# A change to a kernel

A Trainium2 kernel in raw Bass. Each change is traced through the code before it is run; then its result is given, and at the end why.

## The inputs

The reference program's inputs, by name, type and shape:

~~~text
x: float32 [2, 1024, 256]
cond_1024: float32 [2, 256]
L0_cond_weight: float32 [1, 256, 256, 1]
L0_ffn_weight: float32 [256, 256]
L0_ffn_aux_weight1: float32 [256, 256]
L0_ffn_aux_weight2: float32 [256, 256]
L0_ffn_bias: float32 [256]
L1_cond_Wq1: float32 [256, 256]
L1_cond_bq1: float32 [256]
L1_cond_Wq2: float32 [256, 256]
L1_cond_bq2: float32 [256]
L1_cond_Wk1: float32 [256, 256]
L1_cond_bk1: float32 [256]
L1_cond_Wk2: float32 [256, 256]
L1_cond_bk2: float32 [256]
L1_cond_Wv: float32 [512, 256]
L1_cond_bv: float32 [256]
L1_cond_alpha: float32 []
L1_ffn_clip_x: float32 [1]
L1_ffn_clip_down: float32 [1]
L1_ffn_w_gate: float32 [704, 256]
L1_ffn_w_up: float32 [704, 256]
L1_ffn_w_down: float32 [256, 704]
~~~

## The kernel

This version passes the check below. Parts that the changes do not touch are left out, as marked.

~~~python
import math
from contextlib import ExitStack
import concourse.bass as bass
from concourse import mybir
P = 128
B, L, D, I = 2, 1024, 256, 704
DC = D // P
NQ = L // D
TOK = B * L
NT = TOK // P
TPB = L // P
HALF = 512
NH = TOK // HALF
NG = NH
IF = I // P
IREST = I - IF * P
IC = IF + 1
QMAX = 127.0
MAGIC = 1.5 * 2.0 ** 23
MIX_SCALE = 1.0 / math.sqrt(D)
ATT_SCALE = 1.0 / math.sqrt(D)
F32 = mybir.dt.float32
# ... lines 23 to 25 left out
ALU = mybir.AluOpType
ACT = mybir.ActivationFunctionType
X_AXIS = mybir.AxisListType.X
# ... lines 29 to 45 left out
def build_block(nc, x, cond, mix_w, l0_w, l0_a1, l0_a2, l0_bias, wq1, bq1, wq2, bq2, wk1, bk1, wk2, bk2,
# ... lines 47 to 49 left out
    def misc_reads(item):
        return sum(i[0] not in ("query", "value", "rank") for i in misc_order[:misc_at[item] + 1])
    units = [(i, tp * L) for tp in range(B) for i in range(IF)] + [(IF, 0)]
    NU = len(units)
    POOL_UNITS = [1, 3, 5, 7, 9]
    ROWS_FIRST = 4
    WARM0 = 30
    AHEAD = 1
    def units_upto(u, on_pool):
        return sum((v in POOL_UNITS) == on_pool for v in range(u + 1))
    def sums(u):
        return 3 if u == 0 else 2 * (u + 1)
    pieces = [(0, 0, "dve", "pool"), (0, 1, "act", "act"), (0, 2, "dve", "pool"), (0, 3, "dve", "pool"),
              (0, 4, "act", "act"), (0, IF, "dve", "dve"),
              (1, 0, "dve", "pool"), (1, 1, "act", "act"), (1, 2, "dve", "pool"), (1, 3, "dve", "pool"),
              (1, 4, "act", "pool"), (1, IF, "dve", "pool"),
              (2, 0, "dve", "pool"), (2, 1, "act", "act"), (2, 2, "dve", "pool"), (2, 3, "dve", "pool"),
              (2, 4, "act", "pool"),
              (3, 0, "dve", "pool"), (3, 1, "act", "act"), (3, 2, "dve", "pool"), (3, 3, "dve", "pool"),
              (3, 4, "act", "act")]
    def rounded_upto(piece, engine):
        return sum(q[2] == engine for q in pieces[:pieces.index(piece) + 1])
    def widened_upto(piece, engine):
        return sum(q[3] == engine for q in pieces[:pieces.index(piece) + 1])
    with ExitStack() as ctx:
        def sb(name, shape, dt, scope=ctx):
            return scope.enter_context(nc.sbuf_tensor(name, shape, dt))
        def sem(name):
            return ctx.enter_context(nc.semaphore(name))
        ident = sb("ident", [P, P], F32)
# ... lines 80 to 87 left out
        VW = D + 2
# ... lines 89 to 94 left out
        downT = sb("downT", [P, IC, D], BF16)
        on_s = sb("on_s", [P, 2, D], F32)
# ... lines 97 to 99 left out
        hmax = sb("hmax", [P, NU], F32)
        wmax = sb("wmax", [P, 14], F32)
        wsc = sb("wsc", [P, 14], F32)
        winv = sb("winv", [P, 14], F32)
        gus = sb("gus", [P, 12], F32)
        spread = sb("spread", [P, P], F32)
        x1T = sb("x1T", [P, NH, DC, HALF], F32)
        with ExitStack() as scope:
            xn = sb("xn", [P, B, DC, NQ * D], F32, scope)
        with ExitStack() as scope:
            yst = sb("yst", [P, NH, DC, HALF], F32, scope)
        prob = sb("prob", [P, 2, L], F32)
        pth = sb("pth", [P, 2, TPB, P], F32R)
# ... lines 113 to 154 left out
            hq = sb("hq", [P, IF, TOK], BF16, scope)
            hqr = sb("hqr", [P, L], BF16, scope)
            xq = sb("xq", [P, DC, TOK], BF16, scope)
            xi = sb("xi", [P, DC, TOK], I8, scope)
            hi8 = sb("hi8", [P, IF, TOK], I8, scope)
            hir = sb("hir", [P, L], I8, scope)
            sil = sb("sil", [P, 4, L], F32, scope)
            upc = sb("upc", [P, 2, L], F32, scope)
        ps = ctx.enter_context(nc.psum_tensor("ps", [P, 8, HALF], F32))
        MISC = 7
        own_bank = {("out", NT - 1): 6, ("down", 0): 4, ("down", 1): 5, ("up", 1): 7}
        def attended(j):
            return ps[:, 6, (j % 2) * D:(j % 2 + 1) * D] if j < NT - 1 else ps[:, 3, 0:D]
        def probT_bank(j, a):
            return a + (4 if j < NT - 1 else 0)
        EARLY_V = 12
        AMAX_BANK, HMAX_BANK = 1, 5
# ... lines 172 to 182 left out
        def col(name, i=0, n=1):
            a = cs[name][0] + i
            return small[:, a:a + n]
        def flat(t):
            return t.rearrange("p a b -> p (a b)")
# ... lines 188 to 220 left out
        scales_ready = sem("scales_ready")
        ix_ready, xi_dve, xi_act = sem("ix_ready"), sem("xi_dve"), sem("xi_act")
        xq_dve, xq_act, xq_pool = sem("xq_dve"), sem("xq_act"), sem("xq_pool")
        gate_ps, up_ps, sil_ready, upc_ready = sem("gate_ps"), sem("up_ps"), sem("sil_ready"), sem("upc_ready")
        hid_dve, hid_pool = sem("hid_dve"), sem("hid_pool")
        hm_ready, hmT_ps, ih_ready = sem("hm_ready"), sem("hmT_ps"), sem("ih_ready")
        last_y_ready = sem("last_y_ready")
        rounded = {e: sem(f"rounded_{e}") for e in ("dve", "act")}
        hq_ready = {e: sem(f"hq_ready_{e}") for e in ("dve", "act", "pool")}
        yT_ps, yT_ready, y_ps, y_ready, stored = (sem("yT_ps"), sem("yT_ready"), sem("y_ps"), sem("y_ready"),
                                                  sem("stored"))
        def blocks(bank):
            return ps[:, bank, :].rearrange("p (c n) -> p c n", c=DC)
        def square(w):
            return w.rearrange("(c p) n -> p c n", p=P)
        def x_rows(b, c):
            return x[b].rearrange("(c p q) f -> c p (q f)", p=P, q=NQ)[c]
        def half(n):
            return slice((n % 2) * HALF, (n % 2 + 1) * HALF)
        def hidden(u):
            i, t = units[u]
            return hid[:, i, t:t + L] if i < IF else hidr[:]
        def piece_of(full, short, piece):
            n, i = piece[:2]
            s = slice(n * HALF, (n + 1) * HALF)
            return full[:, i, s] if i < IF else short[:, s]
        def x_piece(t, n, c):
            return t[:, c, n * HALF:(n + 1) * HALF]
        def multiplied(u):
            pool_has_it = u in POOL_UNITS
            return hid_pool if pool_has_it else hid_dve, units_upto(u, pool_has_it) + (not pool_has_it)
        block = ctx.enter_context(nc.Block())
        @block.sync
        def _(sp):
            sp.dma_start(wl[:], mix_w.rearrange("a (c p) n z -> p (a c) (n z)", p=P)).then_inc(ld_mix, 16)
            sp.dma_start(xn[:, 0, 0, :], x_rows(0, 0)).then_inc(ld_x[0][0], 16)
            sp.dma_start(a1[:], square(l0_a1)).then_inc(ld_a1, 16)
            sp.dma_start(wf[:], square(l0_w)).then_inc(ld_wf, 16)
            sp.dma_start(a2[:], square(l0_a2)).then_inc(ld_a2, 16)
            sp.dma_start(wq2s[:], square(wq2)).then_inc(ld_qk, 16)
            sp.dma_start(wk2s[:], square(wk2)).then_inc(ld_qk, 16)
            for c in range(DC):
                sp.dma_start(xn[:, 1, c, :], x_rows(1, c)).then_inc(ld_x[1][c], 16)
            sp.dma_start(wq1s[:], square(wq1)).then_inc(ld_q1, 16)
            sp.dma_start(wk1s[:], square(wk1)).then_inc(ld_q1, 16)
            sp.dma_start(wvf[:], wv.rearrange("(c p) n -> p c n", p=P)).then_inc(ld_v, 16)
            sp.wait_ge(g_ps, 1)
            sp.wait_ge(vec_ps, 1)
            for w, wn in ((w_gate, wgn), (w_up, wun)):
                sp.dma_start(wn[:, 0:IF, :], w[0:IF * P, :].rearrange("(c p) n -> p c n", p=P)).then_inc(ld_ffn, 16)
                for side in range(2):
                    sp.dma_start(wn[side * IREST:(side + 1) * IREST, IF, :], w[IF * P:I, :]).then_inc(ld_ffn, 16)
            sp.dma_start(wdn[:], w_down.rearrange("(c p) n -> p c n", p=P)).then_inc(ld_ffn, 16)
            for n in range(NH):
                b, q0 = n // 2, 2 * (n % 2)
                for oc in range(DC):
                    if n * DC + oc + 1 < NH * DC:
                        sp.wait_ge(y_ready, n * DC + oc + 1)
                    else:
                        sp.wait_ge(last_y_ready, 1)
                    sp.dma_start(out[b].rearrange("(c p q) f -> c p (q f)", p=P, q=NQ)[oc][:, q0 * D:(q0 + 2) * D],
                                 yst[:, n, oc, :]).then_inc(stored, 16)
            sp.wait_ge(stored, 16 * NH * DC)
        @block.scalar
        def _(act):
            act.dma_start(ybc[:], cond.partition_broadcast(P)).then_inc(ld_y, 16)
            act.dma_start(xn[:, 0, 1, :], x_rows(0, 1)).then_inc(ld_x[0][1], 16)
            act.wait_ge(ones_ready, 1)
            act.activation(col("junk"), ones[:, 0:1], ACT.Sqrt)
            def copy(dst, src, ready):
                act.activation(dst, src, ACT.Copy).then_inc(ready, 1)
            def row_norms():
                for k in range(0, B * DC, 2):
                    act.wait_ge(v_ready, k + 1)
                    act.activation(outT[:, 0, k * D:(k + 1) * D], wmix[:, k // DC, k % DC, :], ACT.Square,
                                   accum_out=col("ss", k)).then_inc(ss_ready, 1)
                act.wait_ge(s2_ready, 1)
                act.activation(col("rt", 0, 4), col("s2", 0, 4), ACT.Sqrt).then_inc(rt_ready, 1)
            def x_hi(b, c):
                act.wait_ge(ld_x[b][c], 16)
                copy(xh[:, b, c, :], xn[:, b, c, :], xh_ready)
            def mixT_hi(b):
                act.wait_ge(wT_ps, b + 1)
                copy(wTh[:, b], ps[:, 4 + b, :], wTh_ready)
            def mixed_hi(n):
                for c in range(DC):
                    act.wait_ge(ct_ps, n * DC + c + 1)
                    copy(cth[:, n % 2, c, :], ps[:, c, :], cth_ready)
            def layer0_out(n):
                for c in range(DC):
                    act.wait_ge(h_ps, n * DC + c + 1)
                    act.activation(x1T[:, n, c, :], ps[:, 2 + c, :], ACT.Tanh,
                                   bias=cols[:, C_BIAS + c:C_BIAS + c + 1]).then_inc(tanh_ready, 1)
                for c in range(DC):
                    act.wait_ge(x1T_ready, n * DC + c + 1)
                    copy(x1h[:, n // 2, c, half(n)], x1T[:, n, c, :], x1h_ready)
# ... lines 317 to 348 left out
            def query_hi(g, c, src):
                act.activation(xh[:, g // 2, c, half(g)], src, ACT.Identity, bias=col("ucol", c)).then_inc(qh_ready, 1)
            layer0_out(2)
            for c in range(DC):
# ... lines 353 to 355 left out
            def value_hi(v, bank):
                copy(vh[:, v, :], ps[:, bank, 0:D], vh_ready)
            def softmax(j):
                act.wait_ge(nb_ready, j + 1)
                if j >= 2:
                    act.wait_ge(t_ps, 2 * (j - 1))
                if j >= 4:
                    act.wait_ge(o_ready, j - 3)
                act.activation(prob[:, j % 2, :], ps[:, 2 * (j % 2):2 * (j % 2) + 2, :], ACT.Exp,
                               bias=col("nb", j % 2), scale=ATT_SCALE,
                               accum_out=col("ls", j % 4)).then_inc(p_ready, 1)
            def probT_hi(j):
                for a in range(2):
                    act.wait_ge(t_ps, 2 * j + a + 1)
                    if j >= 2:
                        act.wait_ge(o_ps, j - 1)
                    copy(pth[:, j % 2, a * 4:(a + 1) * 4, :], ps[:, probT_bank(j, a), :], pth_ready)
            def out_hi(j):
                act.wait_ge(misc_ps, misc_at[("out", j)] + 1)
                act.wait_ge(rcol_ready, DC)
                for c in range(DC):
                    ins = act.activation(outT[:, c, j * P:(j + 1) * P], ps[:, own_bank.get(("out", j), MISC), c * P:(c + 1) * P], ACT.Identity,
                                         bias=col("rcol", c * B + j // TPB))
                ins.then_inc(misc_used, 1)
# ... lines 380 to 426 left out
            act.wait_ge(scales_ready, 1)
            def silu(u, s=slice(0, L)):
                act.activation(sil[:, u % 4, s], flat(ps[:, 4 * (u % 2):4 * (u % 2) + 2, :])[:, s], ACT.Silu,
                               scale=gus[:, units[u][0]:units[u][0] + 1]).then_inc(sil_ready, 1)
            def up_copy(u):
                m, up_row = units_upto(u, True) - 1, IC + units[u][0]
                act.wait_ge(up_ps, sums(u))
                if m >= 2:
                    act.wait_ge(hid_pool, m - 1)
                act.activation(upc[:, m % 2, :], flat(ps[:, 4 * (u % 2) + 2:4 * (u % 2) + 4, :]), ACT.Copy,
                               scale=gus[:, up_row:up_row + 1]).then_inc(upc_ready, 1)
# ... lines 438 to 443 left out
                act.wait_ge(gate_ps, sums(u))
                if u >= 4:
                    act.wait_ge(*multiplied(u - 4))
                silu(u)
                if u - AHEAD in POOL_UNITS:
                    up_copy(u - AHEAD)
            def rows_out(n, ocs=range(DC)):
                for oc in ocs:
                    act.wait_ge(y_ps, n * DC + oc + 1)
                    copy(yst[:, n, oc, :], ps[:, 4 + 2 * (n % 2) + oc, :], y_ready)
            act.wait_ge(ih_ready, 1)
            for q in pieces:
                if q[2] == "act":
                    act.activation(piece_of(hi8, hir, q), piece_of(hid, hidr, q), ACT.Copy,
                                   scale=col("ih")).then_inc(rounded["act"], 1)
                if q[3] == "act":
                    act.wait_ge(rounded[q[2]], rounded_upto(q, q[2]))
                    copy(piece_of(hq, hqr, q), piece_of(hi8, hir, q), hq_ready["act"])
            for n in range(NH - 1):
                rows_out(n)
            rows_out(NH - 1, [0])
        @block.vector
        def _(dve):
            steps = [0]
            def link(ins):
                steps[0] += 1
                ins.then_inc(dve_step, 1)
                dve.wait_ge(dve_step, steps[0])
            def low(dst, src, hi, ready):
                dve.tensor_tensor(dst, src, hi.bitcast(F32), ALU.subtract).then_inc(ready, 1)
            dve.memset(ones[:], 1.0).then_inc(ones_ready, 1)
            dve.wait_ge(ld_y, 16)
# ... lines 476 to 485 left out
            dve.tensor_scalar(col("s2", 0, 4), col("ss", 0, 4), MIX_SCALE * MIX_SCALE, 1e-8, ALU.mult,
                              ALU.add).then_inc(s2_ready, 1)
            dve.wait_ge(rt_ready, 1)
            link(dve.reciprocal(col("r0", 0, 4), col("rt", 0, 4)))
# ... lines 490 to 494 left out
            for k in range(B * DC):
                w = wmix[:, k // DC, k % DC, :]
                dve.tensor_scalar(w, w, col("dn", k), None, ALU.mult).then_inc(w_ready, 1)
            dve.wait_ge(xh_ready, 2)
            low(xl[:, 0, 1, :], xn[:, 0, 1, :], xh[:, 0, 1, :], xl_ready)
# ... lines 500 to 505 left out
            def mixed_lo(n):
                for c in range(DC):
                    dve.wait_ge(cth_ready, n * DC + c + 1)
                    low(ctl[:, n % 2, c, :], ps[:, c, :], cth[:, n % 2, c, :], ctl_ready)
            def layer0_add(n):
                for c in range(DC):
                    dve.wait_ge(xT_ps, n * DC + c + 1)
                    dve.wait_ge(tanh_ready, n * DC + c + 1)
                    t = x1T[:, n, c, :]
                    dve.scalar_tensor_tensor(out=t, in0=ps[:, 4 + c, :], scalar=1.0, in1=t, op0=ALU.mult,
                                             op1=ALU.add, accum_out=col("xs", n * DC + c)).then_inc(x1T_ready, 1)
            mixed_lo(0)
            mixed_lo(1)
# ... lines 519 to 532 left out
            for c in range(DC):
                dve.scalar_tensor_tensor(out=col("prod", 2 * c, 2), in0=ps[:, 7, 8 + 2 * c:10 + 2 * c],
                                         scalar=cols[:, C_BK1 + c:C_BK1 + c + 1], in1=col("q1", 2 * c, 2),
                                         op0=ALU.add, op1=ALU.mult).then_inc(vec_ready, 1)
            dve.tensor_tensor(col("bb", 0, 2), cols[:, C_BQ2:C_BQ2 + 2], cols[:, C_BK2:C_BK2 + 2],
                              ALU.mult).then_inc(vec_ready, 1)
            mixed_lo(2)
            dve.wait_ge(a1dot_ps, 1)
            dve.tensor_scalar(col("za", 0, 2), ps[:, 7, 16:18], ATT_SCALE, None, ALU.mult).then_inc(za_ready, 1)
            dve.tensor_scalar(col("zn", 0, 2), ps[:, 7, 16:18], -ATT_SCALE, None, ALU.mult).then_inc(za_ready, 1)
            dve.tensor_copy(col("bb", 0, 2), ps[:, 7, 18:20]).then_inc(za_ready, 1)
            dve.wait_ge(za_ready, 3)
# ... lines 545 to 547 left out
            for c in range(DC):
                dve.tensor_scalar(wvh[:, c, D:VW], ones[:, 0:2], col("wbcol", c), None, ALU.mult).then_inc(wv_ready, 1)
            mixed_lo(3)
            dve.wait_ge(wv_ready, 4)
# ... lines 552 to 556 left out
            def broadcast_softmax():
                dve.wait_ge(ea_ready, B)
                link(dve.tensor_scalar(col("se", 0, 2), col("ea", 0, 2), float(L), None, ALU.mult))
                link(dve.reciprocal(col("re", 0, 2), col("se", 0, 2)))
                link(dve.tensor_tensor(col("re", 0, 2), col("re", 0, 2), col("ea", 0, 2), ALU.mult))
                dve.wait_ge(ld_scal, 48)
                link(dve.tensor_scalar(col("nap", 0, 2), col("re", 0, 2), scal[:, 0:1], -1.0, ALU.mult, ALU.mult))
                link(dve.tensor_scalar(col("coef", 0, 2), col("nap", 0, 2), float(L), 1.0, ALU.mult, ALU.add))
                dve.wait_ge(sige_ready, 1)
                link(dve.tensor_scalar(col("sg", 0, 2), col("ew", 0, 2), 1.0, None, ALU.add))
                link(dve.reciprocal(col("sg", 0, 2), col("sg", 0, 2)))
                link(dve.tensor_scalar(col("sg127", 0, 2), col("sg", 0, 2), 1.0 / QMAX, None, ALU.mult))
            def rank_one_vectors():
                xs = col("xs", 0, 8).rearrange("p (b h c) -> p b h c", b=B, h=2)
                link(dve.tensor_tensor(col("xsum", 0, 4).rearrange("p (b c) -> p b c", b=B), xs[:, :, 0, :],
                                       xs[:, :, 1, :], ALU.add))
                for b in range(B):
                    into = [col(v, 0, 4).rearrange("p (c b) -> p c b", b=B)[:, :, b] for v in ("vx", "vc")]
                    dve.tensor_scalar(into[0], col("xsum", b * DC, DC), col("nap", b), None,
                                      ALU.mult).then_inc(vxc_ready, 1)
                    dve.tensor_scalar(into[1], cols[:, C_COND + b * DC:C_COND + (b + 1) * DC], col("coef", b), None,
                                      ALU.mult).then_inc(vxc_ready, 1)
            def query_lo(g, c, src):
                dve.wait_ge(qh_ready, g * DC + c + 1)
                dve.scalar_tensor_tensor(out=xl[:, g // 2, c, half(g)], in0=src, scalar=col("ucol", c),
                                         in1=xh[:, g // 2, c, half(g)].bitcast(F32), op0=ALU.add,
                                         op1=ALU.subtract).then_inc(ql_ready, 1)
# ... lines 584 to 588 left out
            def value_lo(v, bank):
                dve.wait_ge(vh_ready, v + 1)
                dve.tensor_scalar(tcol[:, v:v + 1], ps[:, bank, D:D + 1], col("bb0"), None, ALU.add)
                low(vl[:, v, :], ps[:, bank, 0:D], vh[:, v, :], vl_ready)
            def row_max(j):
                dve.wait_ge(s_ps, j + 1)
                if j >= 2:
                    dve.wait_ge(p_ready, j - 1)
                link(dve.tensor_reduce(col("mx", j % 2), flat(ps[:, 2 * (j % 2):2 * (j % 2) + 2, :]), X_AXIS, ALU.max))
                link(dve.tensor_tensor(col("m2", j % 2), col("mx", j % 2), tcol[:, j:j + 1], ALU.add))
                dve.tensor_scalar(col("nb", j % 2), col("m2", j % 2), tcol[:, j:j + 1], -ATT_SCALE, ALU.subtract,
                                  ALU.mult).then_inc(nb_ready, 1)
            def probT_lo(j):
                for a in range(2):
                    dve.wait_ge(pth_ready, 2 * j + a + 1)
                    low(flat(ptl[:, j % 2, a * 4:(a + 1) * 4, :]), ps[:, probT_bank(j, a), :],
                        flat(pth[:, j % 2, a * 4:(a + 1) * 4, :]), ptl_ready)
            def attention_out(j):
                dve.wait_ge(p_ready, j + 1)
                link(dve.reciprocal(col("rl", j % 2), col("ls", j % 4)))
                dve.wait_ge(o_ps, j + 1)
                if j >= 2:
                    dve.wait_ge(misc_ps, misc_at[("out", j - 2)] + 1)
                dve.tensor_scalar(on_s[:, j % 2, :], attended(j), col("rl", j % 2), None,
                                  ALU.mult).then_inc(o_ready, 1)
            def out_max(j):
                dve.wait_ge(misc_used, misc_reads(("out", j)))
                dve.tensor_reduce(amax[:, j:j + 1], outT[:, :, j * P:(j + 1) * P], mybir.AxisListType.XY, ALU.max,
                                  apply_absolute_value=True).then_inc(am_ready, 1)
            def ffn_weight_scales(k, part):
                dve.wait_ge(ld_ffn, 16 * 7)
                wn, at_col, n = ((wgn, 0, IC // 2), (wun, IC, IC // 2), (wdn, 2 * IC, DC // 2))[k]
                s = slice(at_col + part * n, at_col + (part + 1) * n)
                link(dve.tensor_reduce(wmax[:, s], wn[:, part * n:(part + 1) * n, :], X_AXIS, ALU.max,
                                       apply_absolute_value=True))
                link(dve.tensor_scalar(wsc[:, s], wmax[:, s], 1.0 / QMAX, None, ALU.mult))
                dve.reciprocal(winv[:, s], wsc[:, s]).then_inc(winv_ready, 1)
            for v in range(EARLY_V):
                value_lo(v, 4 + (v + 2) % 4)
# ... lines 628 to 633 left out
            for c in range(DC):
                dve.scalar_tensor_tensor(out=col("rcol", c * B, B), in0=col("coef", 0, 2),
                                         scalar=cols[:, C_BV + c:C_BV + c + 1],
                                         in1=ps[:, MISC, 2 * c:2 * c + 2],
                                         op0=ALU.mult, op1=ALU.add).then_inc(rcol_ready, 1)
            row_max(1)
            for j in range(1, NT):
                items = [i for i in extra.get(j, []) if i[0] in ("query", "value")]
                def extra_lo(item):
                    dve.wait_ge(misc_ps, misc_at[item] + 1)
                    if item[0] == "query":
                        query_lo(item[1], item[2], ps[:, MISC, :])
                    else:
                        value_lo(item[1], MISC)
                if j in (2, EARLY_V):
                    dve.wait_ge(vl_ready, EARLY_V if j == 2 else NT)
                if j >= 2:
                    probT_lo(j - 2)
# ... lines 652 to 674 left out
            def x_round(n, c):
                dve.tensor_scalar(x_piece(xi, n, c), x_piece(outT, n, c), col("ix"), None,
                                  ALU.mult).then_inc(xi_dve, 1)
# ... lines 678 to 681 left out
            x_round(1, 1)
            dve.tensor_scalar(gus[:], wsc[:, 0:12], col("sx"), None, ALU.mult).then_inc(scales_ready, 1)
            for n in range(2, NH):
                for c in range(DC):
                    x_round(n, c)
            dve.wait_ge(scales_ready, 1)
            def multiply(u, s=slice(0, L)):
                i, k = units[u][0], u % 2
                dve.scalar_tensor_tensor(out=hidden(u)[:, s], in0=flat(ps[:, 4 * k + 2:4 * k + 4, :])[:, s],
                                         scalar=gus[:, IC + i:IC + i + 1], in1=sil[:, u % 4, s], op0=ALU.mult,
                                         op1=ALU.mult).then_inc(hid_dve, 1)
            def hidden_max(u):
                dve.tensor_reduce(hmax[:, u:u + 1], hidden(u), X_AXIS, ALU.max,
                                  apply_absolute_value=True).then_inc(hm_ready, 1)
            due = []
            for u in range(NU):
# ... lines 698 to 700 left out
                if u == 0:
                    for a in range(2):
                        dve.wait_ge(sil_ready, a + 1)
                        dve.wait_ge(up_ps, (1, sums(0))[a])
                        multiply(0, slice(a * HALF, (a + 1) * HALF))
                else:
                    dve.wait_ge(sil_ready, u + 2)
                    dve.wait_ge(up_ps, sums(u))
                    multiply(u)
# ... lines 710 to 713 left out
            for v in due:
                dve.wait_ge(*multiplied(v))
                hidden_max(v)
            dve.wait_ge(hm_ready, NU)
            dve.tensor_reduce(col("hm"), hmax[:], X_AXIS, ALU.max).then_inc(hm_ready, 1)
            dve.wait_ge(hmT_ps, 1)
            link(dve.tensor_scalar(spread[:], ps[:, HMAX_BANK, 0:P], col("sg127", 1), None, ALU.mult, ALU.max,
                                   accum_out=col("hs")))
            dve.reciprocal(col("ih"), col("hs")).then_inc(ih_ready, 1)
            dve.wait_ge(ih_ready, 1)
            def down_out(n):
                for c in range(DC):
                    dve.wait_ge(yT_ps, n * DC + c + 1)
                    t = x1T[:, n, c, :]
                    dve.scalar_tensor_tensor(out=t, in0=ps[:, 2 * (n % 2) + c, :], scalar=col("dsc", c), in1=t,
                                             op0=ALU.mult, op1=ALU.add).then_inc(yT_ready, 1)
            for n in range(NH):
                for q in pieces:
                    if q[0] == n and q[2] == "dve":
                        dve.tensor_scalar(piece_of(hi8, hir, q), piece_of(hid, hidr, q), col("ih"), None,
                                          ALU.mult).then_inc(rounded["dve"], 1)
                for q in pieces:
                    if q[0] == n and q[3] == "dve":
                        dve.wait_ge(rounded[q[2]], rounded_upto(q, q[2]))
                        dve.tensor_copy(piece_of(hq, hqr, q), piece_of(hi8, hir, q)).then_inc(hq_ready["dve"], 1)
                if n == 0:
                    link(dve.tensor_scalar(col("dsc", 0, 2), wsc[:, 12:14], col("hs"), None, ALU.mult))
                if n >= 1:
                    down_out(n - 1)
            down_out(NH - 1)
            dve.wait_ge(y_ps, NH * DC)
            dve.tensor_copy(yst[:, NH - 1, DC - 1, :], ps[:, 4 + 2 * ((NH - 1) % 2) + DC - 1, :]).then_inc(last_y_ready, 1)
        @block.gpsimd
        def _(pool):
            pool.memset(ident[:], 0.0).then_inc(zeroed, 1)
            pool.wait_ge(zeroed, 1)
            pool.affine_select(out=ident[:], in_=ident[:], compare_op=ALU.not_equal, fill=1.0, base=0,
                               pattern=[[-1, P]], channel_multiplier=1).then_inc(ident_ready, 1)
            pool.wait_ge(ident_ready, 1)
            pool.tensor_copy(identb[:], ident[:]).then_inc(ident_ready, 1)
            vectors = [(0, cond.rearrange("b (c p) -> (b c) p", p=P))]
            vectors += [(at_row, v.rearrange("(c p) -> c p", p=P)) for at_row, v in
                        ((C_BIAS, l0_bias), (C_BQ1, bq1), (C_BK1, bk1), (C_BQ2, bq2), (C_BK2, bk2), (C_BV, bv))]
            def x_lo(b, c, ready):
                pool.wait_ge(xh_ready, DC * b + c + 1)
                pool.tensor_tensor(xl[:, b, c, :], xn[:, b, c, :], xh[:, b, c, :].bitcast(F32),
                                   ALU.subtract).then_inc(ready, 1)
# ... lines 761 to 764 left out
            for n, s in enumerate((alpha, clip_x, clip_down)):
                pool.dma_start(scal[:, n:n + 1],
                               s.rearrange("(a b) -> a b", a=1).broadcast_to([P, 1])).then_inc(ld_scal, 16)
            steps = [0]
            def link(ins):
                steps[0] += 1
                ins.then_inc(pool_step, 1)
                pool.wait_ge(pool_step, steps[0])
            def x1_lo(n):
                for c in range(DC):
                    pool.wait_ge(x1h_ready, n * DC + c + 1)
                    pool.tensor_tensor(x1l[:, n // 2, c, half(n)], x1T[:, n, c, :],
                                       x1h[:, n // 2, c, half(n)].bitcast(F32), ALU.subtract).then_inc(x1l_ready, 1)
            for c in range(DC):
                x_lo(1, c, xl1_ready)
            for n in range(NH):
                x1_lo(n)
            for k, wn in enumerate((wgn, wun, wdn)):
                pool.wait_ge(winv_ready, 2 * (k + 1))
                if k == 1:
                    pool.wait_ge(w8_ready, IC)
                for i in range(IC if k < 2 else DC):
                    j = k * IC + i
# ... lines 788 to 797 left out
            for m, u in enumerate(POOL_UNITS):
                pool.wait_ge(sil_ready, u + 2)
                pool.wait_ge(upc_ready, m + 1)
                pool.tensor_tensor(hidden(u), upc[:, m % 2, :], sil[:, u % 4, :], ALU.mult).then_inc(hid_pool, 1)
            pool.wait_ge(hid_pool, len(POOL_UNITS))
            pool.wait_ge(ih_ready, 1)
            for q in pieces:
                if q[3] == "pool":
                    pool.wait_ge(rounded[q[2]], rounded_upto(q, q[2]))
                    pool.tensor_copy(piece_of(hq, hqr, q), piece_of(hi8, hir, q)).then_inc(hq_ready["pool"], 1)
        @block.tensor
        def _(pe):
            def square_T(bank, w):
                for i in range(DC):
                    for o in range(DC):
                        last = pe.transpose(ps[:, bank, i * D + o * P:i * D + (o + 1) * P], w[:, o, i * P:(i + 1) * P],
                                            ident[:])
                return last
            def square_mm(bank, aT, b):
                for m in range(DC):
                    for k in range(DC):
                        last = pe.matmul(ps[:, bank, m * D:(m + 1) * D], aT[:, k, m * P:(m + 1) * P], b[:, k, :],
                                         start=(k == 0), stop=(k == DC - 1))
                return last
            def keep_warm(bank, n):
                for _ in range(n):
                    pe.matmul(ps[:, bank, :], identb[:], gateT[:, 0, 0:HALF], start=True, stop=True)
            def three_passes(dst, operands, before=None):
                passes = [p for ah, al, bh, bl in operands for p in ((ah, bh), (ah, bl), (al, bh))]
                for n, (a, b) in enumerate(passes):
                    if before:
                        before(n)
                    last = pe.matmul(dst, a, b, start=(n == 0), stop=(n == len(passes) - 1))
                return last
# ... lines 832 to 859 left out
            def project(n):
                pe.wait_ge(ctl_ready, DC * (n + 1))
                if n == 0:
                    pe.wait_ge(ml_ready, 1)
                for c in range(DC):
                    if n >= 1:
                        pe.wait_ge(tanh_ready, (n - 1) * DC + c + 1)
                    three_passes(ps[:, 2 + c, :], [(mh[:, k, c * P:(c + 1) * P], ml[:, k, c * P:(c + 1) * P],
                                                    cth[:, n % 2, k, :], ctl[:, n % 2, k, :])
                                                   for k in range(DC)]).then_inc(h_ps, 1)
# ... lines 870 to 887 left out
            pe.wait_ge(ld_rows, 16 * 7)
            pe.transpose(ps[:, 6, 0:16], rows[:], ident[0:16, 0:16]).then_inc(rowsT_ps, 1)
            square_mm(3, wfT, a12).then_inc(m_ps, 1)
            pe.wait_ge(ld_qk, 32)
# ... lines 892 to 913 left out
            for k in range(DC):
                pe.matmul(ps[:, 7, 16:18], ones[:], col("prod", 2 * k, 2), start=(k == 0), stop=(k == DC - 1))
            pe.matmul(ps[:, 7, 18:20], ones[:], col("bb", 0, 2), start=True, stop=True).then_inc(a1dot_ps, 1)
            x_T(1)
            project(1)
# ... lines 919 to 921 left out
            def query(g, c, bank):
                b = g // 2
                pe.wait_ge(x1l_ready, DC * (g + 1))
                return three_passes(ps[:, bank, :], [(gh[:, k, c * P:(c + 1) * P], gl[:, k, c * P:(c + 1) * P],
                                                      x1h[:, b, k, half(g)], x1l[:, b, k, half(g)])
                                                     for k in range(DC)])
# ... lines 928 to 933 left out
            def value(v, bank):
                b, t = v // TPB, slice((v % TPB) * P, (v % TPB + 1) * P)
                if v % 4 == 0:
                    pe.wait_ge(x1l_ready, DC * (v // 4 + 1))
                return three_passes(ps[:, bank, 0:VW], [(x1h[:, b, k, t], x1l[:, b, k, t], wvh[:, k, :], wvl[:, k, :])
                                                        for k in range(DC)])
# ... lines 940 to 954 left out
            def prob_T(j):
                pe.wait_ge(p_ready, j + 1)
                for a in range(2):
                    if j == 0:
                        pe.wait_ge(vl_ready, EARLY_V)
                    elif j < NT - 1:
                        pe.wait_ge(ptl_ready, 2 * j + a - 1)
                    for k in range(4):
                        last = pe.transpose(ps[:, probT_bank(j, a), k * P:(k + 1) * P],
                                            prob[:, j % 2, (4 * a + k) * P:(4 * a + k + 1) * P], ident[:])
                    last.then_inc(t_ps, 1)
# ... lines 966 to 972 left out
                def before(n):
                    if n == 12:
                        pe.wait_ge(ptl_ready, 2 * j + 2)
# ... lines 976 to 991 left out
            def out_T(j):
                if ("out", j) not in own_bank:
                    misc_turn(("out", j))
                pe.wait_ge(o_ready, j + 1)
                for c in range(DC):
                    last = pe.transpose(ps[:, own_bank.get(("out", j), MISC), c * P:(c + 1) * P], on_s[:, j % 2, c * P:(c + 1) * P], ident[:])
                last.then_inc(misc_ps, 1)
# ... lines 999 to 1015 left out
            def do_extra(item):
                if own_bank.get(item, MISC) == MISC:
                    misc_turn(item)
                if item[0] == "query":
                    last = query(item[1], item[2], MISC)
                elif item[0] == "value":
                    last = value(item[1], MISC)
                elif item[0] == "rank":
                    last = rank_columns()
                else:
                    last = ffn_weight_T(*item)
                last.then_inc(misc_ps, 1)
            for v in range(EARLY_V):
# ... lines 1029 to 1031 left out
                if v == 2:
                    pe.wait_ge(x1T_ready, DC * NH)
                if v in (4, 8):
                    scores(v // 4 - 1)
# ... lines 1036 to 1038 left out
            def rank_columns():
                pe.wait_ge(vxc_ready, 2 * B)
                for m in range(DC):
                    for k in range(DC):
                        for n, (w, v) in enumerate(((wvf[:, DC + k, :], "vx"), (wvf[:, k, :], "vc"))):
                            last = pe.matmul(ps[:, MISC, 2 * m:2 * m + 2], w[:, m * P:(m + 1) * P], col(v, k * B, B),
                                             start=(k == 0 and n == 0), stop=(k == DC - 1 and n == 1))
                return last
# ... lines 1047 to 1068 left out
            def ffn_half(u, g, a):
                i, t0 = units[u]
                k = u % 2
                for side in range(1 if i < IF else 2):
                    lo, m = (0, P) if i < IF else (side * IREST, IREST)
                    t = t0 + side * L + a * HALF
                    h = t // HALF
                    if h == 0:
                        pe.wait_ge(xq_dve, 1)
                    if h < 2:
                        pe.wait_ge(xq_act, h + 1)
                    if h > 0:
                        pe.wait_ge(xq_pool, 2 * h - 1)
                    for c in range(DC):
                        last = pe.matmul(ps[lo:lo + m, 4 * k + 2 * g + a, :], (gateT, upT)[g][:, c, i * P:i * P + m],
                                         xq[:, c, t:t + HALF], start=(c == 0), stop=(c == DC - 1))
                return last.then_inc(up_ps if g else gate_ps, 1)
            def up_read(u):
                return (upc_ready, units_upto(u, True)) if u in POOL_UNITS else multiplied(u)
            def spread_max(column, bank):
                return pe.transpose(ps[:, bank, 0:P], column.broadcast_to([P, P]), ident[:])
# ... lines 1090 to 1098 left out
            def gate(u):
                pe.wait_ge(sil_ready, u)
                for a in range(2):
                    ffn_half(u, 0, a)
            gate(2)
            for u in range(2, NU):
                if u + 1 < NU:
                    gate(u + 1)
                pe.wait_ge(*up_read(u - 2))
                for a in range(2):
                    ffn_half(u, 1, a)
            pe.wait_ge(sil_ready, NU)
            keep_warm(4, 20)
            pe.wait_ge(hm_ready, NU + 1)
            spread_max(col("hm"), HMAX_BANK).then_inc(hmT_ps, 1)
            keep_warm(4, 8)
            def down(n):
                b = n // 2
                if n == 0:
                    pe.wait_ge(*up_read(NU - 1))
                def product(i, c):
                    dst = ps[:, 2 * (n % 2) + c, :]
                    if i < IF:
                        return pe.matmul(dst, downT[:, i, c * P:(c + 1) * P], hq[:, i, n * HALF:(n + 1) * HALF],
                                         start=(i == 0), stop=False)
                    side = slice(b * IREST, (b + 1) * IREST)
                    return pe.matmul(dst, downT[side, IF, c * P:(c + 1) * P], hqr[side, half(n)], start=False,
                                     stop=True).then_inc(yT_ps, 1)
                def piece_ready(i):
                    q = [q for q in pieces if q[:2] == (n, i)]
                    if q:
                        pe.wait_ge(hq_ready[q[0][3]], widened_upto(q[0], q[0][3]))
                for i in range(IC):
                    piece_ready(i)
                    for c in range(DC):
                        if i == 0 and n >= 2:
                            pe.wait_ge(yT_ready, (n - 2) * DC + c + 1)
                        product(i, c)
            def rows_back(n):
                pe.wait_ge(yT_ready, DC * (n + 1))
                for oc in range(DC):
                    if n >= 2:
                        pe.wait_ge(y_ready, (n - 2) * DC + oc + 1)
                    for k in range(2):
                        for c in range(DC):
                            s = k * D + oc * P
                            last = pe.transpose(ps[:, 4 + 2 * (n % 2) + oc, k * D + c * P:k * D + (c + 1) * P],
                                                x1T[:, n, c, s:s + P], ident[:])
                    last.then_inc(y_ps, 1)
            down(0)
            down(1)
            rows_back(0)
            down(2)
            rows_back(1)
            down(3)
            rows_back(2)
            rows_back(3)
INPUTS = ["x", "cond_1024", "L0_cond_weight", "L0_ffn_weight", "L0_ffn_aux_weight1", "L0_ffn_aux_weight2",
          "L0_ffn_bias", "L1_cond_Wq1", "L1_cond_bq1", "L1_cond_Wq2", "L1_cond_bq2", "L1_cond_Wk1", "L1_cond_bk1",
          "L1_cond_Wk2", "L1_cond_bk2", "L1_cond_Wv", "L1_cond_bv", "L1_cond_alpha", "L1_ffn_clip_x",
          "L1_ffn_clip_down", "L1_ffn_w_gate", "L1_ffn_w_up", "L1_ffn_w_down"]
def kernel(**inputs):
    import numpy as np
# ... lines 1162 to 1165 left out
    for name in INPUTS:
# ... lines 1167 to 1170 left out
        args.append(nc.dram_tensor(f"in_{name}", a.shape, mybir.dt.from_np(a.dtype), kind="ExternalInput").ap())
    args.append(nc.dram_tensor("result", (B, L, D), F32, kind="ExternalOutput").ap())
# ... lines 1173 to 1176 left out
~~~

## The check

Each version is built for the chip and then run in the instruction-level simulator with its race detector on. The run must end, and the outputs must be finite and agree with the reference within bounds. A version can fail by a data race, a semaphore race, a deadlock, NaN or inf, wrong values, a read of memory that it has not written, or a refusal by the build. The simulator fills memory that was never written with NaN and refuses most reads of bytes that still belong to an earlier tile.

## Change 1, to the kernel above

~~~diff
--- before.py
+++ after.py
@@ -62,11 +62,14 @@
     pieces = [(0, 0, "dve", "pool"), (0, 1, "act", "act"), (0, 2, "dve", "pool"), (0, 3, "dve", "pool"),
               (0, 4, "act", "act"), (0, IF, "dve", "dve"),
               (1, 0, "dve", "pool"), (1, 1, "act", "act"), (1, 2, "dve", "pool"), (1, 3, "dve", "pool"),
-              (1, 4, "act", "pool"), (1, IF, "dve", "pool"),
-              (2, 0, "dve", "pool"), (2, 1, "act", "act"), (2, 2, "dve", "pool"), (2, 3, "dve", "pool"),
-              (2, 4, "act", "pool"),
-              (3, 0, "dve", "pool"), (3, 1, "act", "act"), (3, 2, "dve", "pool"), (3, 3, "dve", "pool"),
+              (1, 4, "act", "act"), (1, IF, "dve", "pool"),
+              (2, 0, "dve", "pool"), (2, 1, "act", "act"), (2, 2, "dve", "pool"), (2, 3, "dve", "act"),
+              (2, 4, "act", "act"),
+              (3, 0, "dve", "pool"), (3, 1, "act", "act"), (3, 2, "dve", "pool"), (3, 3, "dve", "act"),
               (3, 4, "act", "act")]
+    add_on = [("pool", "pool"), ("pool", "pool"), ("pool", "dve"), ("pool", "dve")]
+    def added_upto(n, oc):
+        return sum(add_on[i][j] == add_on[n][oc] for i in range(n + 1) for j in range(DC) if (i, j) <= (n, oc))
     def rounded_upto(piece, engine):
         return sum(q[2] == engine for q in pieces[:pieces.index(piece) + 1])
     def widened_upto(piece, engine):
@@ -103,6 +106,7 @@
         winv = sb("winv", [P, 14], F32)
         gus = sb("gus", [P, 12], F32)
         spread = sb("spread", [P, P], F32)
+        wbc = on_s
         x1T = sb("x1T", [P, NH, DC, HALF], F32)
         with ExitStack() as scope:
             xn = sb("xn", [P, B, DC, NQ * D], F32, scope)
@@ -224,11 +228,11 @@
         gate_ps, up_ps, sil_ready, upc_ready = sem("gate_ps"), sem("up_ps"), sem("sil_ready"), sem("upc_ready")
         hid_dve, hid_pool = sem("hid_dve"), sem("hid_pool")
         hm_ready, hmT_ps, ih_ready = sem("hm_ready"), sem("hmT_ps"), sem("ih_ready")
-        last_y_ready = sem("last_y_ready")
+        x1b_ps, x1n_ready, wbc_ps, wbc_ready = sem("x1b_ps"), sem("x1n_ready"), sem("wbc_ps"), sem("wbc_ready")
         rounded = {e: sem(f"rounded_{e}") for e in ("dve", "act")}
         hq_ready = {e: sem(f"hq_ready_{e}") for e in ("dve", "act", "pool")}
-        yT_ps, yT_ready, y_ps, y_ready, stored = (sem("yT_ps"), sem("yT_ready"), sem("y_ps"), sem("y_ready"),
-                                                  sem("stored"))
+        y_ps, scaled_ready, stored = sem("y_ps"), sem("scaled_ready"), sem("stored")
+        y_ready = {e: sem(f"y_ready_{e}") for e in ("dve", "pool")}
         def blocks(bank):
             return ps[:, bank, :].rearrange("p (c n) -> p c n", c=DC)
         def square(w):
@@ -274,10 +278,7 @@
             for n in range(NH):
                 b, q0 = n // 2, 2 * (n % 2)
                 for oc in range(DC):
-                    if n * DC + oc + 1 < NH * DC:
-                        sp.wait_ge(y_ready, n * DC + oc + 1)
-                    else:
-                        sp.wait_ge(last_y_ready, 1)
+                    sp.wait_ge(y_ready[add_on[n][oc]], added_upto(n, oc))
                     sp.dma_start(out[b].rearrange("(c p q) f -> c p (q f)", p=P, q=NQ)[oc][:, q0 * D:(q0 + 2) * D],
                                  yst[:, n, oc, :]).then_inc(stored, 16)
             sp.wait_ge(stored, 16 * NH * DC)
@@ -447,10 +448,12 @@
                 silu(u)
                 if u - AHEAD in POOL_UNITS:
                     up_copy(u - AHEAD)
-            def rows_out(n, ocs=range(DC)):
-                for oc in ocs:
-                    act.wait_ge(y_ps, n * DC + oc + 1)
-                    copy(yst[:, n, oc, :], ps[:, 4 + 2 * (n % 2) + oc, :], y_ready)
+            for m in range(NH * DC):
+                act.wait_ge(x1b_ps, m + 1)
+                copy(yst[:, m // DC, m % DC, :], ps[:, (0, 1, 4)[m % 3], :], x1n_ready)
+            act.wait_ge(wbc_ps, 1)
+            for k in range(2):
+                copy(wbc[:, k, :], ps[:, HMAX_BANK, D:2 * D], wbc_ready)
             act.wait_ge(ih_ready, 1)
             for q in pieces:
                 if q[2] == "act":
@@ -459,9 +462,6 @@
                 if q[3] == "act":
                     act.wait_ge(rounded[q[2]], rounded_upto(q, q[2]))
                     copy(piece_of(hq, hqr, q), piece_of(hi8, hir, q), hq_ready["act"])
-            for n in range(NH - 1):
-                rows_out(n)
-            rows_out(NH - 1, [0])
         @block.vector
         def _(dve):
             steps = [0]
@@ -721,12 +721,20 @@
                                    accum_out=col("hs")))
             dve.reciprocal(col("ih"), col("hs")).then_inc(ih_ready, 1)
             dve.wait_ge(ih_ready, 1)
-            def down_out(n):
-                for c in range(DC):
-                    dve.wait_ge(yT_ps, n * DC + c + 1)
-                    t = x1T[:, n, c, :]
-                    dve.scalar_tensor_tensor(out=t, in0=ps[:, 2 * (n % 2) + c, :], scalar=col("dsc", c), in1=t,
-                                             op0=ALU.mult, op1=ALU.add).then_inc(yT_ready, 1)
+            def scaled(n):
+                for oc in range(DC):
+                    dve.wait_ge(y_ps, n * DC + oc + 1)
+                    dve.scalar_tensor_tensor(out=x1T[:, n, oc, :].rearrange("p (k d) -> p k d", k=2),
+                                             in0=ps[:, 2 * n + oc, :].rearrange("p (k d) -> p k d", k=2),
+                                             scalar=col("hs"), in1=wbc[:], op0=ALU.mult,
+                                             op1=ALU.mult).then_inc(scaled_ready, 1)
+                for oc in range(DC):
+                    if add_on[n][oc] == "dve":
+                        dve.wait_ge(scaled_ready, n * DC + oc + 1)
+                        dve.tensor_tensor(yst[:, n, oc, :], x1T[:, n, oc, :], yst[:, n, oc, :],
+                                          ALU.add).then_inc(y_ready["dve"], 1)
+            dve.wait_ge(wbc_ready, 2)
+            dve.wait_ge(x1n_ready, NH * DC)
             for n in range(NH):
                 for q in pieces:
                     if q[0] == n and q[2] == "dve":
@@ -736,13 +744,9 @@
                     if q[0] == n and q[3] == "dve":
                         dve.wait_ge(rounded[q[2]], rounded_upto(q, q[2]))
                         dve.tensor_copy(piece_of(hq, hqr, q), piece_of(hi8, hir, q)).then_inc(hq_ready["dve"], 1)
-                if n == 0:
-                    link(dve.tensor_scalar(col("dsc", 0, 2), wsc[:, 12:14], col("hs"), None, ALU.mult))
                 if n >= 1:
-                    down_out(n - 1)
-            down_out(NH - 1)
-            dve.wait_ge(y_ps, NH * DC)
-            dve.tensor_copy(yst[:, NH - 1, DC - 1, :], ps[:, 4 + 2 * ((NH - 1) % 2) + DC - 1, :]).then_inc(last_y_ready, 1)
+                    scaled(n - 1)
+            scaled(NH - 1)
         @block.gpsimd
         def _(pool):
             pool.memset(ident[:], 0.0).then_inc(zeroed, 1)
@@ -801,10 +805,22 @@
                 pool.tensor_tensor(hidden(u), upc[:, m % 2, :], sil[:, u % 4, :], ALU.mult).then_inc(hid_pool, 1)
             pool.wait_ge(hid_pool, len(POOL_UNITS))
             pool.wait_ge(ih_ready, 1)
-            for q in pieces:
-                if q[3] == "pool":
-                    pool.wait_ge(rounded[q[2]], rounded_upto(q, q[2]))
-                    pool.tensor_copy(piece_of(hq, hqr, q), piece_of(hi8, hir, q)).then_inc(hq_ready["pool"], 1)
+            pool.wait_ge(x1n_ready, NH * DC)
+            def add_rows(n):
+                for oc in range(DC):
+                    if add_on[n][oc] == "pool":
+                        pool.wait_ge(scaled_ready, n * DC + oc + 1)
+                        pool.tensor_tensor(yst[:, n, oc, :], x1T[:, n, oc, :], yst[:, n, oc, :],
+                                           ALU.add).then_inc(y_ready["pool"], 1)
+            for n in range(NH):
+                for q in pieces:
+                    if q[0] == n and q[3] == "pool":
+                        pool.wait_ge(rounded[q[2]], rounded_upto(q, q[2]))
+                        pool.tensor_copy(piece_of(hq, hqr, q), piece_of(hi8, hir, q)).then_inc(hq_ready["pool"], 1)
+                if n >= 2:
+                    add_rows(n - 2)
+            add_rows(NH - 2)
+            add_rows(NH - 1)
         @block.tensor
         def _(pe):
             def square_T(bank, w):
@@ -1107,52 +1123,49 @@
                 pe.wait_ge(*up_read(u - 2))
                 for a in range(2):
                     ffn_half(u, 1, a)
-            pe.wait_ge(sil_ready, NU)
-            keep_warm(4, 20)
+            pe.wait_ge(sil_ready, NU + 1)
+            for m in range(NH * DC):
+                n, oc = m // DC, m % DC
+                if m >= 3:
+                    pe.wait_ge(x1n_ready, m - 2)
+                for k in range(2):
+                    for c in range(DC):
+                        s = k * D + oc * P
+                        last = pe.transpose(ps[:, (0, 1, 4)[m % 3], k * D + c * P:k * D + (c + 1) * P],
+                                            x1T[:, n, c, s:s + P], ident[:])
+                last.then_inc(x1b_ps, 1)
+            for c in range(DC):
+                last = pe.transpose(ps[:, HMAX_BANK, D + c * P:D + (c + 1) * P],
+                                    wsc[:, 12 + c:13 + c].broadcast_to([P, P]), ident[:])
+            last.then_inc(wbc_ps, 1)
+            pe.wait_ge(wbc_ready, 2)
             pe.wait_ge(hm_ready, NU + 1)
             spread_max(col("hm"), HMAX_BANK).then_inc(hmT_ps, 1)
             keep_warm(4, 8)
             def down(n):
                 b = n // 2
                 if n == 0:
+                    pe.wait_ge(x1n_ready, NH * DC)
+                    pe.wait_ge(ih_ready, 1)
                     pe.wait_ge(*up_read(NU - 1))
-                def product(i, c):
-                    dst = ps[:, 2 * (n % 2) + c, :]
-                    if i < IF:
-                        return pe.matmul(dst, downT[:, i, c * P:(c + 1) * P], hq[:, i, n * HALF:(n + 1) * HALF],
-                                         start=(i == 0), stop=False)
-                    side = slice(b * IREST, (b + 1) * IREST)
-                    return pe.matmul(dst, downT[side, IF, c * P:(c + 1) * P], hqr[side, half(n)], start=False,
-                                     stop=True).then_inc(yT_ps, 1)
-                def piece_ready(i):
+                for i in range(IC):
                     q = [q for q in pieces if q[:2] == (n, i)]
                     if q:
                         pe.wait_ge(hq_ready[q[0][3]], widened_upto(q[0], q[0][3]))
-                for i in range(IC):
-                    piece_ready(i)
-                    for c in range(DC):
-                        if i == 0 and n >= 2:
-                            pe.wait_ge(yT_ready, (n - 2) * DC + c + 1)
-                        product(i, c)
-            def rows_back(n):
-                pe.wait_ge(yT_ready, DC * (n + 1))
-                for oc in range(DC):
-                    if n >= 2:
-                        pe.wait_ge(y_ready, (n - 2) * DC + oc + 1)
-                    for k in range(2):
-                        for c in range(DC):
+                    for oc in range(DC):
+                        for k in range(2):
                             s = k * D + oc * P
-                            last = pe.transpose(ps[:, 4 + 2 * (n % 2) + oc, k * D + c * P:k * D + (c + 1) * P],
-                                                x1T[:, n, c, s:s + P], ident[:])
-                    last.then_inc(y_ps, 1)
-            down(0)
-            down(1)
-            rows_back(0)
-            down(2)
-            rows_back(1)
-            down(3)
-            rows_back(2)
-            rows_back(3)
+                            dst = ps[:, 2 * n + oc, k * D:(k + 1) * D]
+                            if i < IF:
+                                t = n * HALF + s
+                                pe.matmul(dst, hq[:, i, t:t + P], downT[:, i, :], start=(i == 0 and k == 0), stop=False)
+                            else:
+                                side, t = slice(b * IREST, (b + 1) * IREST), n % 2 * HALF + s
+                                last = pe.matmul(dst, hqr[side, t:t + P], downT[side, IF, :], start=False, stop=(k == 1))
+                        if i == IF:
+                            last.then_inc(y_ps, 1)
+            for n in range(NH):
+                down(n)
 INPUTS = ["x", "cond_1024", "L0_cond_weight", "L0_ffn_weight", "L0_ffn_aux_weight1", "L0_ffn_aux_weight2",
           "L0_ffn_bias", "L1_cond_Wq1", "L1_cond_bq1", "L1_cond_Wq2", "L1_cond_bq2", "L1_cond_Wk1", "L1_cond_bk1",
           "L1_cond_Wk2", "L1_cond_bk2", "L1_cond_Wv", "L1_cond_bv", "L1_cond_alpha", "L1_ffn_clip_x",
~~~

### Trace

1. Hunks in order.
 - `pieces`: (1,4), (2,3), (2,4) and (3,3) are now widened by act; `add_on` and `added_upto` are added.
 - `wbc = on_s`, a second name for [P, 2, D] F32.
 - Semaphores: `last_y_ready`, `yT_ps` and `yT_ready` go; `x1b_ps`, `x1n_ready`, `wbc_ps`, `wbc_ready` and `scaled_ready` come; `y_ready` is split into dve and pool.
 - sync: one wait per store, on `y_ready[engine]`.
 - act: eight copies from banks 0, 1, 4 to `yst`, two from bank 5 to `wbc`; `rows_out` goes.
 - dve: `scaled` replaces `down_out`; the `dsc` op and the last copy go.
 - pool: pieces are looped by n, with `add_rows`.
 - PE: early transposes of `x1T` and of two `wsc` columns; `down` makes rows in banks 2n+oc; `rows_back` and `keep_warm(4, 20)` go.

2. Are banks 0, 1, 4 and 5 free for the early transposes? NU = 11. Unit 10 has k = 0: gate in banks 0,1, up in 2,3. Unit 9 has gate in 4,5, up in 6,7. Dve waits `sil_ready, u + 2` for unit u, so unit 0 counts twice and unit 10 gives 12. `pe.wait_ge(sil_ready, NU + 1)` asks for 12, so `silu(9)` and `silu(10)` have read banks 4,5 and 0,1. Dve's `multiply(10)` may still read 2,3, which the transposes do not touch.

3. Ring of three banks. m = 0, 1, 2 go to 0, 1, 4 without a wait. m = 3 waits `x1n_ready` 1, the copy of m = 0 out of bank 0. m = 5 waits 3, the copy of bank 4. m = 7 waits 5, the copy of m = 4 out of bank 1. Act waits `x1b_ps, m + 1`, incremented on the eighth-bank-order's last transpose of each m. Every reuse follows its read.

4. Bank 5: two transposes into columns D to 2D, then `wbc_ps`; act copies twice; PE waits `wbc_ready, 2` before `spread_max` writes columns 0 to P. Could `keep_warm(4, 8)` meet the copy of m = 5 from bank 4? The Trainium skill's PSUM page says the ScalarE queue is strict FIFO, and that copy precedes the `wbc` copies, so `wbc_ready` 2 covers it.

5. Content of `wbc`. The input is column 12+c broadcast along the free axis, so each output row holds `wsc[p, 12+c]` at c*P+p. `wdn` is loaded as "(c p) n -> p c n", so column d carries the scale of output d. It matches `downT[:, i, :]`, whose columns are d. The call site of `ffn_weight_scales` is left out. Among printed lines `gus` reads `wsc` later, and `scales_ready` gates silu, hence the PE wait.

6. Who else owns `on_s`? Attention writes it in dve and PE reads it in `out_T`. PE is past those transposes when `wbc_ps` fires, and act writes only after `wbc_ps`. Dve's own reads of `wbc` wait `wbc_ready, 2`.

7. `yst` is written earlier than before. Its scope is closed before `prob` and `pth` are made: 16 KiB per partition against 8 + 8 KiB, and `xn` is 16 KiB too, so these likely share addresses. `prob` is read by PE in `prob_T`; `pth` by PE and by dve's `low`, whose `ptl_ready` PE awaits. The copies start after `x1b_ps`, later in PE's program than all of attention. `xn`'s readers are older still. The overlap is ordered.

8. Does `scaled` overwrite `x1T` too early? The transposes are its last readers; their copies raise `x1n_ready`, and dve waits for `NH * DC` = 8 before the n loop. Pool waits for 8 as well before touching `yst`.

9. `down` banks: n = 0 uses 0,1; n = 1 uses 2,3; n = 2 uses 4,5; n = 3 uses 6,7. Banks 0,1,4: `x1n_ready` 8. Bank 5: dve's read for `spread` is over at `ih_ready` 1. Banks 2,3: `up_read(10)` is `hid_dve` at 6 + 1 = 7. Banks 6,7: `up_copy(9)` is issued by act at u = 10, before the x1n copies, so FIFO and `x1n_ready` 8 cover it. The removed `yT_ready` and `y_ready` waits guarded bank reuse, which no longer happens.

10. Flags: two column groups share a bank. `start=(i == 0 and k == 0)` clears the whole bank for M = 128, and k = 1, i = 0 finds clear bits and overwrites. The Trainium skill's PSUM page names this idiom: first_mm only on the first matmul there, disjoint columns. For i = 1..5 both halves add. `stop` lands only on k = 1; the page says last_mm has no observable effect.

11. Operands: stationary `hq[:, i, t:t+P]` is [128,128], moving `downT[:, i, :]` is [128,256], both BF16. For i = IF, both start at partition 0 or 64 with 64 rows. Rows are tokens n*512 + k*256 + oc*128 + p, the same as the residual transpose's `s`, columns k*D + d. Thus `yst`, `x1T` and the store agree. For n = 3, t = 512 + s ends at 1024 = L for `hqr`.

12. Arithmetic: `scaled` gives ps * hs * wbc, formerly ps * (wsc * hs). One PSUM input, shapes [P,2,256] each. `hs` was settled by `link`. The following add waits `scaled_ready, n*DC+oc+1`, so the read after write on dve is held.

13. Counts. Pool adds (0,0),(0,1),(1,0),(1,1),(2,0),(3,0): 1 to 6, and `added_upto(2, 0)` = 5. Dve adds (2,1),(3,1): 1, 2. Each `y_ready` has one producing engine. Widening still follows list order per engine, so `widened_upto` holds.

14. Deadlock? Dve rounds n = 1, then `scaled(0)` needs `y_ps` 2, which needs n = 0 pieces only. Act reaches (2,3), needing dve's n = 2 rounding, which follows `scaled(0)` but not `scaled(1)`. Pool widens n = 2 before `add_rows(0)`, whose `scaled_ready` 2 comes from `scaled(0)`. Pool widens n = 3 after `add_rows(0)`; dve rounds n = 3 after `scaled(1)`, needing only n = 1 pieces. `scaled(3)` needs all n = 3 pieces, none behind it. `spread_max` awaits act's `wbc` copies, which await only PE. No cycle.

15. Bank conflicts at the end: dve reads bank 2n+oc only after its `y_ps`, and PE never returns there. Pool touches SBUF alone.

16. The riskiest new access is the early write of `yst` and the reuse of banks 4 to 7 by `down`; `pe.wait_ge(x1n_ready, NH * DC)` together with `ih_ready` closes the banks, and `x1b_ps` closes `yst`. No fault was found, so the forecast is a pass, with left-out lines as the remaining doubt.

Verdict before the run: it passes the check (chance of passing: 88 in 100).

### Result

The version passed the check.

## Why change 1 passed

A near version failed with a data race:

~~~text
PsumBankConflict: PSUM bank conflict (core 0): PE WRITE(ps) and the earlier Activation READ(ps) both use PSUM bank 0, partitions 0-31, and nothing orders them: the earlier instruction is Activation instruction #177 and engine PE is only synchronized with Activation instructions through #176.
Prior Instruction I-503 : ACT Activation wait:S[hid_dve]>=5 out=[dt.float32@sil_set+2048:[[4096, 128], [1, 1024]]] in=[dt.float32@ps_set:[[4096, 128], [1, 1024]], 0, dt.float32@gus_set+5:[[12, 128], [1, 1]], 0] func=ActivationFunctionType.Silu  update:S[sil_ready]++1
[cut]
~~~

From that version to this one:

~~~diff
--- before.py
+++ after.py
@@ -1124,5 +1124,5 @@
                 for a in range(2):
                     ffn_half(u, 1, a)
-            pe.wait_ge(sil_ready, NU)
+            pe.wait_ge(sil_ready, NU + 1)
             for m in range(NH * DC):
                 n, oc = m // DC, m % DC
@@ -1159,8 +1159,8 @@
                             if i < IF:
                                 t = n * HALF + s
-                                pe.matmul(dst, hq[:, i, t:t + P], downT[:, i, :], start=(i == 0), stop=False)
+                                pe.matmul(dst, hq[:, i, t:t + P], downT[:, i, :], start=(i == 0 and k == 0), stop=False)
                             else:
                                 side, t = slice(b * IREST, (b + 1) * IREST), n % 2 * HALF + s
-                                last = pe.matmul(dst, hqr[side, t:t + P], downT[side, IF, :], start=False, stop=True)
+                                last = pe.matmul(dst, hqr[side, t:t + P], downT[side, IF, :], start=False, stop=(k == 1))
                         if i == IF:
                             last.then_inc(y_ps, 1)
~~~

The place most easily broken is PE's reuse of banks 0, 1 and 4 for the early `x1T` transposes. Act still has to read banks 0 and 1 for the gate of unit 10. By the code, unit 0 raises `sil_ready` twice, since dve waits `u + 2` for later units. The eleven units therefore give 12, and `pe.wait_ge(sil_ready, NU + 1)` waits until `silu(10)` has read its gate.

The near version waited only for `NU` = 11, which is `silu(9)`. Its message matches unit 10:
- `sil_set+2048` is slot 10 % 4 = 2;
- `gus_set+5` is row `IF`;
- `hid_dve` >= 5 is `multiplied(6)`.

PE was synchronized through Activation #176 only, and the read was #177. The message names bank 0 and a PE write; the first transpose, m = 0, is the likely partner.

The near diff also had `start=(i == 0)`. By the Trainium skill's PSUM page, a second first_mm clears the bits of the whole bank in its quadrants, so at i = 1 the k = 0 half would lose its first partial sum. `start=(i == 0 and k == 0)` prevents that. No printed run reached this fault (not run alone). The page gives `last_mm` no observable effect on hardware; the `stop` edit was not run alone.

On a chip. No chip run of this version is shown, and a pass in the simulator leaves that open.

The trace in hindsight. The forecast was right. Step 2 decided it, by counting 12 and naming `silu(10)` on banks 0,1; step 10 closed the start flags.

Step 9 is false in "The removed `yT_ready` and `y_ready` waits guarded bank reuse": `pe.wait_ge(yT_ready, DC * (n + 1))` in `rows_back` also held PE until dve had written the `x1T` it transposed.

Step 5 rested partly on a left-out call site, and the `gus` line that it names reads only `wsc[:, 0:12]`, not columns 12 and 13. Printed lines close it: `silu(9)` waits for `hid_pool` 3, and pool reaches its units only after `winv_ready` 6, so `wsc` columns 12 and 13 are written.

The pass shows, for the simulator, that the address overlap which step 7 called likely does no harm if it exists, and that the waits of step 14 form no cycle.

To carry over. When a change lets PE reuse PSUM banks earlier, recount the guarding semaphore from all its increments, including a unit that increments twice. When two column groups interleave in one bank and the same quadrants, check that no matmul there but the first has the start flag.
